# Perceiver block: cross-attention, rotary causal self-attention and top-two expert feed-forward

A Trainium2 kernel in Tile, and a series of changes to it. Each change is traced through the code, then its result is given.

The kernel handles 16 batch elements with three generators per element: `scores` forms the cross-attention logits, `gather` weights the context by them, and `attend` runs rotary causal self-attention. `together` interleaves their steps, so that round `b` holds `attend(b)`, `gather(b + 1)` and `scores(b + 2)`; afterwards `experts` treats four elements per call. Precise matmuls split each operand into `hi` and `lo` F32R parts and add three products in a PSUM bank; the ScalarE copies `hi`, and the VectorE or GpSimd subtracts to get `lo`. Context arrives through `stage` tiles, which `Stream.get` loads two ahead. Order comes from tracked dependencies between tiles and from the slots of each tag, which are handed out in the order of first writes.

## The inputs

The reference program's inputs, by name, type and shape:

~~~text
x: float32 [16, 128, 512]
ctx_1024: float32 [16, 2048, 512]
L0_attn_Wq_down: float32 [512, 1024]
L0_attn_Wk_down: float32 [512, 1024]
L0_attn_Wv_down: float32 [512, 1024]
L0_attn_Wq_up_c: float32 [64, 16]
L0_attn_Wq_up_e: float32 [64, 16]
L0_attn_Wk_up_c: float32 [64, 16]
L0_attn_Wk_up_e: float32 [64, 16]
L0_attn_Wv_up: float32 [64, 32]
L0_attn_Wc: float32 [512, 512]
L0_ffn_Wr: float32 [8, 512]
L0_ffn_A: float32 [8, 64, 512]
L0_ffn_Bw: float32 [8, 512, 64]
~~~

## The kernel

This version passes the check below.

~~~python
import math
from contextlib import ExitStack
import numpy as np
import concourse.bass as bass
import concourse.tile as tile
from concourse import bacc, mybir
from concourse._compat import with_exitstack
from concourse.bass_utils import run_bass_kernel_spmd
F32 = mybir.dt.float32
F32R = mybir.dt.float32r
AF = mybir.ActivationFunctionType
ALU = mybir.AluOpType
AX = mybir.AxisListType
PSUM = bass.MemoryType.PSUM
DRAM = bass.MemoryType.DRAM
P = 128
B, S, V, D = 16, 128, 2048, 512
H, L, DH = 16, 64, 32
DE = DH // 2
E, R = 8, 64
KC = D // P
VC = V // 512
HC = H // 4
GB = 4
EPS = 1e-5
SCALE = 1.0 / math.sqrt(DH)
NEG = -1e30
C_ID, C_MASK, C_COS, C_SIN, C_RANK = 0, 128, 256, 272, 288
C_N = 296
POOL_T = (3, 7)
POOL_N = (3, 7)
AHEAD = 2
def constants():
    c = np.zeros((P, C_N), np.float32)
    c[:, C_ID : C_ID + P] = np.eye(P)
    c[:, C_MASK : C_MASK + P] = np.where(np.tril(np.ones((S, S), bool)), 0.0, NEG)
    inv = (1.0 / np.float32(10000.0) ** (np.arange(0, DE, 2, dtype=np.float32) / DE)).astype(np.float32)
    freqs = np.arange(S, dtype=np.float32)[:, None] * inv[None, :]
    emb = np.concatenate((freqs, freqs), axis=-1)
    c[:, C_COS : C_COS + DE] = np.cos(emb)
    c[:, C_SIN : C_SIN + DE] = np.sin(emb) * np.tile(np.array([-1.0, 1.0], np.float32), DE // 2)
    c[:, C_RANK : C_RANK + E] = np.arange(E, 0, -1)
    return c
class Split:
    def __init__(self, hi, lo):
        self.hi, self.lo = hi, lo
    def __getitem__(self, at):
        return Split(self.hi[at], self.lo[at])
    def flat(self, pattern):
        return Split(self.hi.rearrange(pattern), self.lo.rearrange(pattern))
@with_exitstack
def perceiver_block(ctx: ExitStack, tc: tile.TileContext, io: dict, out: bass.AP):
    nc = tc.nc
    const = ctx.enter_context(tc.tile_pool(name="const", bufs=1))
    sb = ctx.enter_context(tc.tile_pool(name="sb", bufs=1))
    ps = ctx.enter_context(tc.tile_pool(name="ps", bufs=1, space=PSUM))
    dram = ctx.enter_context(tc.tile_pool(name="dram", bufs=1, space=DRAM))
    BUFS = {
        "stage": 4, "ctxT_hi": 2, "ctxT_lo": 2, "ctx_hi": 2, "ctx_lo": 2, "sc": 2,
        "pT_hi": 2, "pT_lo": 2, "x": 3, "h": 1, "h1": 1, "hT_hi": 1, "hT_lo": 1, "hT1_hi": 1, "hT1_lo": 1, "x1": 2, "f2k": 3,
        "qk": 1, "qT_hi": 1, "qT_lo": 1, "att": 4, "aT": 2,
    }
    def new(tag, shape, name, dt=F32):
        return sb.tile(shape, dt, tag=tag, name=name, bufs=BUFS.get(tag, 2))
    PBUFS = {"sc": 2, "trB": 1, "av": 1, "tr": 2, "acc": 2}
    def bank(tag, name):
        return ps.tile([P, 512], F32, tag=tag, name=name, bufs=PBUFS[tag])
    def new_split(tag, shape, name):
        return Split(
            new(f"{tag}_hi", shape, f"{name}_hi", F32R), new(f"{tag}_lo", shape, f"{name}_lo", F32R)
        )
    def split(dst, src, low=None):
        nc.scalar.copy(dst.hi, src)
        (low or nc.vector).tensor_tensor(dst.lo, src, dst.hi.bitcast(F32), ALU.subtract)
    def product(acc, a, b, start, stop):
        nc.tensor.matmul(acc, a.hi, b.hi, start=start, stop=False)
        nc.tensor.matmul(acc, a.hi, b.lo, start=False, stop=False)
        nc.tensor.matmul(acc, a.lo, b.hi, start=False, stop=stop)
    cst = const.tile([P, C_N], F32, name="cst")
    nc.sync.dma_start(cst, io["consts"])
    ident = cst[:, C_ID : C_ID + P]
    mask = cst[:, C_MASK : C_MASK + S]
    mhalf = const.tile([P, 1], F32, name="mhalf")
    nc.gpsimd.memset(mhalf, -0.5)
    kb = Split(
        const.tile([P, HC, 4, S], F32R, name="kb_hi"), const.tile([P, HC, 4, S], F32R, name="kb_lo")
    )
    nc.gpsimd.memset(kb.hi.bitcast(F32), 0.0)
    nc.gpsimd.memset(kb.lo.bitcast(F32), 0.0)
    spill = dram.tile([B, S, D], F32, name="spill")
    w_r = const.tile([P, KC, E], F32, name="w_r")
    nc.gpsimd.dma_start(w_r, io["WrT"].rearrange("(c p) n -> p c n", p=P))
    def small(n, tag, name, parts=P):
        return new(tag, [parts, n], name)
    def layernorm(src, name, tag="h"):
        stats = small(6, "stats", f"st_{name}")
        nc.vector.bn_stats(stats, src)
        mv = small(2, "mv", f"mv_{name}")
        nc.vector.bn_aggr(mv, stats)
        rstd = small(1, "rstd", f"rs_{name}")
        nc.gpsimd.tensor_scalar_add(rstd, mv[:, 1:2], EPS)
        nc.gpsimd.tensor_tensor(rstd, rstd, mhalf, ALU.pow)
        h = new(tag, [P, D], f"h_{name}")
        nc.vector.tensor_scalar(h, src, mv[:, 0:1], rstd, ALU.subtract, ALU.mult)
        return h
    def turned(src, name, at=0, tag="tr"):
        tr = bank(tag, f"tr_{name}")
        for c in range(4):
            nc.tensor.transpose(
                tr[:, c * P : (c + 1) * P], src[:, at + c * P : at + (c + 1) * P], ident
            )
        return tr
    def blocks(tr):
        return tr.rearrange("p (c t) -> p c t", c=4)
    w = {}
    def load_weights():
        for n in "qkvc":
            w[n] = Split(
                const.tile([P, KC, D], F32R, name=f"w_{n}_hi", tag=f"w_{n}_hi", bufs=1),
                const.tile([P, KC, D], F32R, name=f"w_{n}_lo", tag=f"w_{n}_lo", bufs=1),
            ) if n != "c" else None
        ups = {}
        for n in "qkv":
            up = ups[n] = const.tile([P, 2 * DH], F32, name=f"up_{n}")
            nc.gpsimd.memset(up, 0.0)
            for j in range(2):
                rows, at = slice(j * L, (j + 1) * L), j * DH
                if n == "v":
                    nc.gpsimd.dma_start(up[rows, at : at + DH], io["Wv_up"])
                else:
                    nc.gpsimd.dma_start(up[rows, at : at + DE], io[f"W{n}_up_c"])
                    nc.gpsimd.dma_start(up[rows, at + DE : at + DH], io[f"W{n}_up_e"])
        for n in "qkv":
            down = []
            for g, part in enumerate(("hi", "lo")):
                t = const.tile([P, 4, D], F32, tag=f"w_c_{part}", name=f"down_{n}_{g}", bufs=1)
                nc.sync.dma_start(
                    t, io[f"W{n}_downT"][g * 512 : (g + 1) * 512].rearrange("(a p) c -> p a c", p=P)
                )
                down.append(t)
            yield
            for c in range(KC):
                fold = bank("acc", f"fold_{n}_{c}")
                for pair in range(H // 2):
                    nc.tensor.matmul(
                        fold[:, pair * 2 * DH : (pair + 1) * 2 * DH],
                        down[pair // 4][:, pair % 4, c * P : (c + 1) * P],
                        ups[n],
                        start=True,
                        stop=True,
                    )
                split(w[n][:, c, :], fold)
                yield
        w["c"] = Split(
            const.tile([P, KC, D], F32R, name="w_c_hi", tag="w_c_hi", bufs=1),
            const.tile([P, KC, D], F32R, name="w_c_lo", tag="w_c_lo", bufs=1),
        )
        for i in range(2):
            t = new("stage", [P, 2, D], f"wc_{i}")
            nc.sync.dma_start(t, io["Wc"].rearrange("(c p) n -> p c n", p=P)[:, 2 * i : 2 * i + 2])
            split(w["c"][:, 2 * i : 2 * i + 2, :], t)
        yield
    class Stream:
        def __init__(self, tag, source, pool_parts):
            self.tag, self.source, self.pool_parts = tag, source, pool_parts
            self.ready, self.n = {}, 0
        def get(self, k):
            while self.n < min(k + 1 + AHEAD, 2 * VC * B):
                i = self.n
                t = new("stage", [P, 2, 512], f"{self.tag}_st_{i}")
                nc.sync.dma_start(t, self.source(*divmod(i, 2 * VC)))
                s = new_split(self.tag, [P, 2, 512], f"{self.tag}_{i}")
                split(s, t, nc.gpsimd if i % (2 * VC) in self.pool_parts else None)
                self.ready[i] = s
                self.n += 1
            return self.ready.pop(k)
    def source_T(b, i):
        v, half = divmod(i, 2)
        return io["ctxT"][b, half * 256 : (half + 1) * 256, v * 512 : (v + 1) * 512].rearrange(
            "(c p) n -> p c n", p=P
        )
    def source_N(b, i):
        return io["ctx"][b, i * 256 : (i + 1) * 256].rearrange("(j p) d -> p j d", p=P)
    stream_T = Stream("ctxT", source_T, POOL_T)
    stream_N = Stream("ctx", source_N, POOL_N)
    state, tokens = {}, {}
    def scores(b):
        x = new("x", [P, D], f"x_{b}")
        nc.sync.dma_start(x, io["x"][b])
        h = layernorm(x, f"1_{b}", "h1")
        hT = new_split("hT1", [P, KC, S], f"hT1_{b}")
        split(hT, blocks(turned(h, f"1_{b}", 0, "trB")))
        yield
        sc = new("sc", [P, V], f"sc_{b}")
        mx = small(VC, "mx", f"mx_{b}")
        for v in range(VC):
            acc = bank("sc", f"psc_{b}_{v}")
            for half in range(2):
                ct = stream_T.get((b * VC + v) * 2 + half)
                for j in range(2):
                    c = 2 * half + j
                    product(acc, hT[:, c, :], ct[:, j, :], c == 0, c == KC - 1)
                if half == 1:
                    nc.vector.tensor_scalar(
                        sc[:, v * 512 : (v + 1) * 512], acc, 1.0, None, ALU.mult, ALU.max,
                        accum_out=mx[:, v : v + 1],
                    )
                yield
        nm = small(1, "nm", f"nm_{b}")
        nc.vector.tensor_reduce(nm, mx, AX.X, ALU.max, negate=True)
        den = small(1, "den", f"den_{b}")
        nc.scalar.activation(sc, sc, AF.Exp, bias=nm, accum_out=den)
        rden = small(1, "rden", f"rden_{b}")
        nc.vector.reciprocal(rden, den)
        state[b] = (x, sc, rden)
        yield
    def gather(b):
        x, sc, rden = state.pop(b)
        def turn(v):
            pT = new_split("pT", [P, 4, P], f"pT_{b}_{v}")
            split(pT, blocks(turned(sc, f"p_{b}_{v}", v * 512, "trB")))
            return pT
        acc = bank("av", f"av_{b}")
        ahead = turn(0)
        yield
        for v in range(VC):
            now = ahead
            for half in range(2):
                ct = stream_N.get((b * VC + v) * 2 + half)
                for j in range(2):
                    n = 2 * half + j
                    product(
                        acc, now[:, n, :], ct[:, j, :],
                        v == 0 and n == 0, v == VC - 1 and n == 3,
                    )
                if half == 0 and v + 1 < VC:
                    ahead = turn(v + 1)
                yield
        x1 = new("x1", [P, D], f"x1_{b}")
        nc.vector.scalar_tensor_tensor(x1, acc, rden, x, ALU.mult, ALU.add)
        tokens[b] = x1
        yield
    def attend(b):
        x1 = tokens.pop(b)
        h = layernorm(x1, f"2_{b}")
        hT = new_split("hT", [P, KC, S], f"hT2_{b}")
        yield
        split(hT, blocks(turned(h, f"2_{b}")))
        yield
        qk = new("qk", [P, 2, D], f"qk_{b}")
        vv = new("f2k", [P, D], f"vv_{b}")
        for i, n in enumerate("qkv"):
            acc = bank("acc", f"{n}_{b}")
            for c in range(KC):
                product(acc, hT[:, c, :], w[n][:, c, :], c == 0, c == KC - 1)
                if c == 1:
                    yield
            nc.scalar.copy(vv if n == "v" else qk[:, i, :], acc)
            if n == "k":
                e = qk.rearrange("p i (h f) -> p (i h) f", f=DH)[:, :, DE:]
                rot = new("f2k", [P, 2 * H, DE], f"rot_{b}")
                for odd in range(2):
                    nc.gpsimd.tensor_tensor(
                        rot[:, :, odd::2],
                        e[:, :, 1 - odd :: 2],
                        cst[:, None, C_SIN + odd : C_SIN + DE : 2].to_broadcast([P, 2 * H, DE // 2]),
                        ALU.mult,
                    )
                nc.vector.tensor_tensor(
                    e, e, cst[:, None, C_COS : C_COS + DE].to_broadcast([P, 2 * H, DE]), ALU.mult
                )
                nc.vector.tensor_tensor(e, e, rot, ALU.add)
            yield
        qT = new_split("qT", [P, HC, S], f"qT_{b}")
        split(qT, blocks(turned(qk[:, 0, :], f"q_{b}")))
        kT = blocks(turned(qk[:, 1, :], f"k_{b}"))
        for j in range(4):
            rows = slice(j * DH, (j + 1) * DH)
            split(kb[rows, :, j, :], kT[rows])
        yield
        nmx = small(H, "nmx", f"nmx_{b}")
        sm = small(H, "sm", f"sm_{b}")
        rsm = small(H, "rsm", f"rsm_{b}")
        atts = []
        for c in range(HC):
            acc = bank("acc", f"pss_{b}_{c}")
            product(acc, qT[:, c, :], kb[:, c].flat("p h t -> p (h t)"), True, True)
            att = new("att", [P, 4, S], f"att_{b}_{c}")
            hs = slice(4 * c, 4 * c + 4)
            for i in range(4):
                nc.vector.tensor_tensor_reduce(
                    att[:, i, :], acc[:, i * S : (i + 1) * S], mask, 1.0, -3e38, ALU.add, ALU.max,
                    accum_out=nmx[:, 4 * c + i : 4 * c + i + 1],
                )
            nc.vector.tensor_scalar_mul(nmx[:, hs], nmx[:, hs], -SCALE)
            for i in range(4):
                at = 4 * c + i
                nc.scalar.activation(
                    att[:, i, :], att[:, i, :], AF.Exp,
                    bias=nmx[:, at : at + 1], scale=SCALE, accum_out=sm[:, at : at + 1],
                )
            nc.vector.reciprocal(rsm[:, hs], sm[:, hs])
            nc.gpsimd.tensor_tensor(
                att, att, rsm[:, hs, None].to_broadcast([P, 4, S]), ALU.mult
            )
            atts.append(att)
            yield
        acc = bank("acc", f"y_{b}")
        for c in range(HC):
            aT = new("aT", [P, 4, S], f"aT_{b}_{c}")
            nc.scalar.copy(
                aT, blocks(turned(atts[c].rearrange("p h t -> p (h t)"), f"a_{b}_{c}"))
            )
            for j in range(4):
                at = c * P + j * DH
                nc.tensor.matmul(
                    acc[j * DH : (j + 1) * DH, c * P : (c + 1) * P],
                    vv[:, at : at + DH], aT[:, j, :], start=True, stop=True,
                )
            yield
        yT = new_split("hT", [P, HC, S], f"yT_{b}")
        split(yT, blocks(acc))
        acc = bank("acc", f"o_{b}")
        yield
        for c in range(HC):
            product(acc, yT[:, c, :], w["c"][:, c, :], c == 0, c == HC - 1)
        x2 = new("f2k", [P, D], f"x2_{b}")
        nc.vector.tensor_tensor(x2, acc, x1, ALU.add)
        nc.gpsimd.dma_start(spill[b], x2)
        yield
    def load_experts():
        for n, tag, key in (("a", "ctxT", "AT"), ("b", "ctx", "BT")):
            w[n] = []
            for i in range(2):
                t = new("stage", [P, 2, D], f"w{n}_{i}")
                nc.sync.dma_start(t, io[key].rearrange("(c p) n -> p c n", p=P)[:, 2 * i : 2 * i + 2])
                s = new_split(tag, [P, 2, D], f"w_{n}_{i}")
                split(s, t)
                w[n].append(s)
    def experts(b0):
        hT = Split(
            new("sc", [P, KC, GB, S], f"hT3_hi_{b0}", F32R), new("sc", [P, KC, GB, S], f"hT3_lo_{b0}", F32R)
        )
        first = small(KC * GB, "first", f"first_{b0}")
        res = []
        for g in range(GB):
            x2 = new("x", [P, D], f"x3_{b0}_{g}")
            nc.sync.dma_start(x2, spill[b0 + g])
            h = layernorm(x2, f"3_{b0}_{g}")
            r = new("att", [P, D], f"res_{b0}_{g}")
            nc.gpsimd.tensor_tensor(r, x2, h, ALU.add)
            res.append(r)
            split(hT[:, :, g, :], blocks(turned(h, f"3_{b0}_{g}")))
            yield
        first = first.rearrange("p (c g) -> p c g", c=KC)
        nc.gpsimd.tensor_tensor(
            first, hT.hi[:, :, :, 0].bitcast(F32), hT.lo[:, :, :, 0].bitcast(F32), ALU.add
        )
        lg = bank("tr", f"lg_{b0}")
        for c in range(KC):
            nc.tensor.matmul(
                lg[:GB, :E], first[:, c, :], w_r[:, c, :], start=(c == 0), stop=(c == KC - 1)
            )
        def tiny(n, tag):
            return new(f"g_{tag}", [GB, n], f"g_{tag}_{b0}")
        rank = cst[:GB, C_RANK : C_RANK + E]
        z = tiny(E, "z")
        nc.vector.tensor_copy(z, lg[:GB, :E])
        top, best = [], []
        for n in range(2):
            m, key, k, one = tiny(1, f"m{n}"), tiny(E, f"key{n}"), tiny(1, f"k{n}"), tiny(E, f"one{n}")
            nc.vector.tensor_reduce(m, z, AX.X, ALU.max)
            nc.vector.scalar_tensor_tensor(key, z, m, rank, ALU.is_equal, ALU.mult)
            nc.vector.tensor_reduce(k, key, AX.X, ALU.max)
            nc.vector.tensor_scalar(one, rank, k, None, ALU.is_equal)
            top.append(m)
            best.append(one)
            if n == 0:
                rest = tiny(E, "rest")
                nc.vector.scalar_tensor_tensor(rest, one, -3e38, z, ALU.mult, ALU.add)
                z = rest
        nm, ex, dn = tiny(1, "nm"), tiny(1, "ex"), tiny(1, "dn")
        nc.vector.tensor_scalar_mul(nm, top[0], -1.0)
        nc.scalar.activation(ex, top[1], AF.Exp, bias=nm)
        nc.vector.tensor_scalar_add(dn, ex, 1.0)
        nc.vector.reciprocal(dn, dn)
        gate = tiny(E, "gate")
        nc.vector.scalar_tensor_tensor(gate, best[1], ex, best[0], ALU.mult, ALU.add)
        wide = new("x1", [GB, E, R], f"wide_{b0}")
        nc.vector.tensor_scalar(wide, gate[:, :, None].to_broadcast([GB, E, R]), dn, None, ALU.mult)
        yield
        gp = bank("tr", f"gp_{b0}")
        for m in range(KC):
            nc.tensor.matmul(
                gp[:, m * GB : (m + 1) * GB],
                wide.rearrange("b e r -> b (e r)")[:, m * P : (m + 1) * P],
                ident[:GB, :GB],
                start=True,
                stop=True,
            )
        gT = small(KC * GB, "gT", f"gT_{b0}")
        nc.vector.tensor_copy(gT, gp[:, : KC * GB])
        mid = []
        for m in range(KC):
            if m % 2 == 0:
                pair = Split(
                    new("stage", [P, 2, GB, S], f"mid_hi_{b0}_{m}", F32R),
                    new("stage", [P, 2, GB, S], f"mid_lo_{b0}_{m}", F32R),
                )
            acc = bank("sc", f"mid_{b0}_{m}")
            for c in range(KC):
                product(
                    acc,
                    w["a"][c // 2][:, c % 2, m * P : (m + 1) * P],
                    hT[:, c].flat("p g t -> p (g t)"),
                    c == 0,
                    c == KC - 1,
                )
            gated = new("f2k", [P, GB, S], f"gated_{b0}_{m}")
            nc.vector.tensor_tensor(
                gated,
                acc.rearrange("p (g t) -> p g t", g=GB),
                gT[:, m * GB : (m + 1) * GB, None].to_broadcast([P, GB, S]),
                ALU.mult,
            )
            split(pair[:, m % 2], gated)
            mid.append(pair[:, m % 2])
            yield
        for g in range(GB):
            acc = bank("acc", f"ffn_{b0}_{g}")
            for m in range(KC):
                product(acc, mid[m][:, g, :], w["b"][m // 2][:, m % 2, :], m == 0, m == KC - 1)
            o = new("x1", [P, D], f"out_{b0}_{g}")
            nc.vector.tensor_tensor(o, acc, res[g], ALU.add)
            nc.gpsimd.dma_start(out[b0 + g], o)
            yield
    def together(*parts):
        parts = [[g, n, 0] for g, n in parts]
        while parts:
            p = min(parts, key=lambda p: (p[2] + 0.5) / p[1])
            p[2] += 1
            if next(p[0], parts) is parts:
                parts.remove(p)
    def drain(g):
        for _ in g:
            pass
    folding = load_weights()
    together((scores(0), 10), (folding, 16))
    together((scores(1), 10), (gather(0), 10))
    for b in range(B):
        parts = [(attend(b), 20)]
        if b + 1 < B:
            parts.append((gather(b + 1), 10))
        if b + 2 < B:
            parts.append((scores(b + 2), 10))
        together(*parts)
        if b == B - 2:
            load_experts()
    for b0 in range(0, B, GB):
        drain(experts(b0))
def kernel(**inputs):
    def laid(a):
        return np.ascontiguousarray(a)
    p = {k.removeprefix("L0_attn_").removeprefix("L0_ffn_"): np.asarray(v) for k, v in inputs.items()}
    arrays = {
        "x": laid(p["x"]),
        "ctx": laid(p["ctx_1024"]),
        "ctxT": laid(p["ctx_1024"].transpose(0, 2, 1)),
        "Wq_downT": laid(p["Wq_down"].T),
        "Wk_downT": laid(p["Wk_down"].T),
        "Wv_downT": laid(p["Wv_down"].T),
        "Wq_up_c": laid(p["Wq_up_c"]),
        "Wq_up_e": laid(p["Wq_up_e"]),
        "Wk_up_c": laid(p["Wk_up_c"]),
        "Wk_up_e": laid(p["Wk_up_e"]),
        "Wv_up": laid(p["Wv_up"]),
        "Wc": laid(p["Wc"]),
        "WrT": laid(p["Wr"].T),
        "AT": laid(p["A"].reshape(E * R, D).T),
        "BT": laid(p["Bw"].transpose(0, 2, 1).reshape(E * R, D)),
        "consts": constants(),
    }
    nc = bacc.Bacc("TRN2", target_bir_lowering=False, num_devices=1)
    io = {
        n: nc.dram_tensor(f"in_{n}_dram", a.shape, F32, kind="ExternalInput").ap()
        for n, a in arrays.items()
    }
    out = nc.dram_tensor("out_0_dram", (B, S, D), F32, kind="ExternalOutput").ap()
    with tile.TileContext(nc) as tc:
        perceiver_block(tc, io, out)
    r = run_bass_kernel_spmd(nc, [{f"in_{n}_dram": a for n, a in arrays.items()}], core_ids=[0])
    return r.results[0]["out_0_dram"]
~~~

## The check

Each version is built for the chip and then run in the instruction-level simulator with its race detector on. The run must end, and the outputs must be finite and agree with the reference within bounds. A version can fail by a data race (a PSUM bank conflict among them), a semaphore race, a deadlock, NaN or inf, wrong values, a read of memory that it has not written, or a refusal by the build. The simulator fills memory that was never written with NaN and refuses most reads of bytes that still belong to an earlier tile. Tile gives a tile its slot at its first write; tiles of one tag take their slots in the order in which the code first writes them, while other ready work may be reordered; a deadlock over slots is found when the kernel is built.

## Change 1, to the kernel above

~~~diff
--- before.py
+++ after.py
@@ -362,7 +362,7 @@
                 lg[:GB, :E], first[:, c, :], w_r[:, c, :], start=(c == 0), stop=(c == KC - 1)
             )
         def tiny(n, tag):
-            return new(f"g_{tag}", [GB, n], f"g_{tag}_{b0}")
+            return sb.tile([GB, n], F32, tag=f"g_{tag}", name=f"g_{tag}_{b0}", bufs=1)
         rank = cst[:GB, C_RANK : C_RANK + E]
         z = tiny(E, "z")
         nc.vector.tensor_copy(z, lg[:GB, :E])
@@ -386,10 +386,10 @@
         nc.vector.reciprocal(dn, dn)
         gate = tiny(E, "gate")
         nc.vector.scalar_tensor_tensor(gate, best[1], ex, best[0], ALU.mult, ALU.add)
-        wide = new("x1", [GB, E, R], f"wide_{b0}")
+        wide = new("hT1_lo", [GB, E, R], f"wide_{b0}")
         nc.vector.tensor_scalar(wide, gate[:, :, None].to_broadcast([GB, E, R]), dn, None, ALU.mult)
         yield
-        gp = bank("tr", f"gp_{b0}")
+        gp = bank("av", f"gp_{b0}")
         for m in range(KC):
             nc.tensor.matmul(
                 gp[:, m * GB : (m + 1) * GB],
~~~

The change gives each `g_` tile of `experts` one slot, moves `wide` from tag `x1` to `hT1_lo`, and moves `gp` from bank tag `tr` to `av`. Two things are to be checked: whether every single-slot `g_` tile has had its last read before the next call of `experts` writes its successor, and whether the `hT1_lo` and `av` slots are free when `wide` and `gp` are first written.

The 14 `g_` tags are written and read inside one call of `experts`. `z` is last read by `rest`, `rest` by `key1`, `m0` by `nm`, `m1` and `nm` by `ex`, and `one0`, `one1` and `ex` by `gate`. `gate` and `dn` are last read by the `tensor_scalar` that writes `wide`. No such read needs a `g_` tile of a later call, and the calls are drained one after another, so each slot is released before its successor is written.

The last `hT1_lo` tile of `scores` belongs to `scores(15)` in round 13, whose products free it. `wide` has 8 × 64 floats, 2 KiB per partition, as [P, KC, S] has. Its only readers are the four `gp` matmuls.

The one `av` bank was last held by `av_15`, which `x1_15` reads in round 14. Each `gp` matmul has `start=True`; by the Trainium skill (PSUM — Partial Sum Buffer) that clears bits and leaves data, and no column accumulates. `gT` copies exactly the 16 written columns and frees the bank for the next call.

Verdict: it passes the check.

Result: the version passed the check.

## Change 2, to the kernel above

~~~diff
--- before.py
+++ after.py
@@ -56,13 +56,16 @@
     ps = ctx.enter_context(tc.tile_pool(name="ps", bufs=1, space=PSUM))
     dram = ctx.enter_context(tc.tile_pool(name="dram", bufs=1, space=DRAM))
     BUFS = {
-        "stage": 4, "ctxT_hi": 2, "ctxT_lo": 2, "ctx_hi": 2, "ctx_lo": 2, "sc": 2,
-        "pT_hi": 2, "pT_lo": 2, "x": 3, "h": 1, "h1": 1, "hT_hi": 1, "hT_lo": 1, "hT1_hi": 1, "hT1_lo": 1, "x1": 2, "f2k": 3,
-        "qk": 1, "qT_hi": 1, "qT_lo": 1, "att": 4, "aT": 2,
+        "yT_hi": 1, "yT_lo": 1,
+        "stage": 4, "ctx_hi": 5, "ctx_lo": 5, "sc": 2,
+        "pT_hi": 2, "pT_lo": 2, "x": 2, "h": 1, "h1": 1, "hT_hi": 1, "hT_lo": 1, "hT1_hi": 1, "hT1_lo": 1, "x1": 3, "f2k": 2, "vv": 2,
+        "qk": 1, "qT_hi": 1, "qT_lo": 1, "att": 3, "aT": 2,
     }
     def new(tag, shape, name, dt=F32):
         return sb.tile(shape, dt, tag=tag, name=name, bufs=BUFS.get(tag, 2))
-    PBUFS = {"sc": 2, "trB": 1, "av": 1, "tr": 2, "acc": 2}
+    PBUFS = {
+        "yT_hi": 1, "yT_lo": 1,
+        "sc": 2, "trB": 1, "av": 1, "tr": 2, "acc": 2}
     def bank(tag, name):
         return ps.tile([P, 512], F32, tag=tag, name=name, bufs=PBUFS[tag])
     def new_split(tag, shape, name):
@@ -85,11 +88,9 @@
     kb = Split(
         const.tile([P, HC, 4, S], F32R, name="kb_hi"), const.tile([P, HC, 4, S], F32R, name="kb_lo")
     )
-    nc.gpsimd.memset(kb.hi.bitcast(F32), 0.0)
-    nc.gpsimd.memset(kb.lo.bitcast(F32), 0.0)
     spill = dram.tile([B, S, D], F32, name="spill")
+    rest_of = dram.tile([B, S, D], F32, name="rest_of")
     w_r = const.tile([P, KC, E], F32, name="w_r")
-    nc.gpsimd.dma_start(w_r, io["WrT"].rearrange("(c p) n -> p c n", p=P))
     def small(n, tag, name, parts=P):
         return new(tag, [parts, n], name)
     def layernorm(src, name, tag="h"):
~~~

The change resizes several tags in `BUFS`, adds entries to `BUFS` and `PBUFS`, declares `rest_of`, and deletes the memsets of `kb` and the load of `w_r`. Two things are to be checked: whether the slots of `att` suffice for the tiles that `attend` and `experts` hold at once, and whether every element of `kb` and `w_r` that a matmul reads has been written.

`attend` holds four `att` tiles against three slots, but `att_0` is last read by its own transposes, which need no `att_3`. In `experts`, `res_3` waits for the add of `out_0`, which needs `hT` and `mid` but not `res_3`. Three slots close no circle.

`split(kb[rows, :, j, :], kT[rows])` writes 4 of the 16 row-by-`j` blocks, and the `pss` matmul reads all 16. Nothing writes `w_r`, which the `lg` matmul reads. Both are reads of unwritten memory, but the build has to lay out the pools first.

The layout decides. `ctx_hi` and `ctx_lo` take 5 × 4 KiB each, 40 KiB, while `Stream` still allocates `ctxT` under its own tag with the default two slots, 16 KiB. With `stage` 16, `sc` 16, `pT` 8 and 44 KiB for the other large tags, `sb` needs 140 KiB before its small tiles. `const` holds about 82 KiB, 80 of them in `w` and `kb`. The Trainium skill (SBUF — State Buffer) gives about 208 KiB usable, which leaves about 126. The pool `sb` does not fit.

Verdict: the build refuses it.

Result: the version was refused by the build.

~~~text
ValueError: Not enough space for pool "sb" with 141.9375 kb per partition, max_allocated=0 in MemoryType.SB. There was 125.78125 kb per partition left
  Pool allocated at kernel.py:55
  line 491, in kernel: perceiver_block(tc, io, out)
~~~

## Change 3, to the kernel above

~~~diff
--- before.py
+++ after.py
@@ -57,7 +57,7 @@
     dram = ctx.enter_context(tc.tile_pool(name="dram", bufs=1, space=DRAM))
     BUFS = {
         "stage": 4, "ctxT_hi": 2, "ctxT_lo": 2, "ctx_hi": 2, "ctx_lo": 2, "sc": 2,
-        "pT_hi": 2, "pT_lo": 2, "x": 3, "h": 1, "h1": 1, "hT_hi": 1, "hT_lo": 1, "hT1_hi": 1, "hT1_lo": 1, "x1": 2, "f2k": 3,
+        "pT_hi": 2, "pT_lo": 2, "x": 3, "h": 1, "h1": 1, "hT_hi": 1, "hT_lo": 1, "hT1_hi": 1, "hT1_lo": 1, "x1": 3, "f2k": 2, "vv": 2,
         "qk": 1, "qT_hi": 1, "qT_lo": 1, "att": 4, "aT": 2,
     }
     def new(tag, shape, name, dt=F32):
~~~

The change gives tag `x1` three slots and `f2k` two, and adds a `BUFS` entry `vv`. Two things are to be checked: whether the `f2k` tiles `rot`, `vv`, `x2` and `gated` can each obtain a slot without waiting on a release that itself waits on them, and whether the resized tags still fit in SBUF beside the other tiles.

In `attend` the first writes under `f2k` come in the order `rot`, `vv`, `x2`: `vv` is created early but written only by the `nc.scalar.copy` after the third projection. `rot` is last read by `nc.vector.tensor_tensor(e, e, rot, ALU.add)`, which needs `qk` and no other `f2k` tile. `vv` is last read by the matmuls into `y`, which need `aT`. `x2` takes the slot of `rot`, and is freed by its store to `spill`. The next `rot` takes the slot of `vv`, whose readers do not need `x2`.

In `experts` each `gated` is written from a bank and `gT`, and freed by the two halves of its `split`, so two slots alternate. No release of an `f2k` tile waits for a later one.

Each `x1` and `f2k` slot is 2 KiB: [P, D], [P, 2 * H, DE] and [GB, E, R] all come to 512 floats per partition. One slot more and one fewer leave the total as it was, about 122 KiB, and `vv` is no tag that any `new` call uses, so it takes no space.

Verdict: it passes the check.

Result: the version passed the check.

## Change 4, to the kernel above

~~~diff
--- before.py
+++ after.py
@@ -218,9 +218,9 @@
         x, sc, rden = state.pop(b)
         def turn(v):
             pT = new_split("pT", [P, 4, P], f"pT_{b}_{v}")
-            split(pT, blocks(turned(sc, f"p_{b}_{v}", v * 512, "trB")))
+            split(pT, blocks(turned(sc, f"p_{b}_{v}", v * 512)))
             return pT
-        acc = bank("av", f"av_{b}")
+        acc = bank("acc", f"av_{b}")
         ahead = turn(0)
         yield
         for v in range(VC):
@@ -283,7 +283,7 @@
         rsm = small(H, "rsm", f"rsm_{b}")
         atts = []
         for c in range(HC):
-            acc = bank("acc", f"pss_{b}_{c}")
+            acc = bank("sc", f"pss_{b}_{c}")
             product(acc, qT[:, c, :], kb[:, c].flat("p h t -> p (h t)"), True, True)
             att = new("att", [P, 4, S], f"att_{b}_{c}")
             hs = slice(4 * c, 4 * c + 4)
~~~

The change moves the transposes of `gather` to bank tag `tr`, its accumulator to `acc`, and the `pss` tiles of `attend` to `sc`. Two things are to be checked: whether the two `acc` slots serve `attend` while `gather` holds its accumulator, and whether `psc` and `pss` tiles, taking the two `sc` slots in code order, are always released without a circular wait.

`av` holds one `acc` slot from the second step of `gather` until `x1` reads it. Beside it `attend` writes `q`, `k`, `v`, `y`, `o` in turn: three are emptied by `nc.scalar.copy`, `y` by `split(yT, blocks(acc))`, `o` by the add into `x2`. No such read needs `av` or a later `acc` tile, so one slot serves all five.

With weights 20 and 10, first writes of a round under `sc` run `psc` 0, `psc` 1, `pss` 0, `pss` 1, `psc` 2, `pss` 2, `pss` 3, `psc` 3. Each `pss` is emptied by four `tensor_tensor_reduce` calls into one of four `att` slots. Each `psc` is emptied by `tensor_scalar` once its `ctxT` tiles have arrived.

Those share `stage` with the `ctx` tiles, which `gather` frees through `turn`. Under `tr` the order is `turn(0)`, `2_b`, `turn(1)`, `turn(2)`, `q`, `k`, `turn(3)`, and only then the transposes of `atts`. Thus no `tr` tile of its round that `gather` waits behind depends on a `pss`; the next round's `turn(0)` does stand behind the transposes of `atts`, but their `pss` tiles need only `stage` tiles written before the first `ctx` tile of that next element. So `psc` 2 completes while `pss` 2 and 3 use the other slot.

Verdict: it passes the check.

Result: the version passed the check.

## Change 5, on top of change 4

~~~diff
--- before.py
+++ after.py
@@ -57,12 +57,12 @@
     dram = ctx.enter_context(tc.tile_pool(name="dram", bufs=1, space=DRAM))
     BUFS = {
         "stage": 4, "ctxT_hi": 2, "ctxT_lo": 2, "ctx_hi": 2, "ctx_lo": 2, "sc": 2,
-        "pT_hi": 2, "pT_lo": 2, "x": 3, "h": 1, "h1": 1, "hT_hi": 1, "hT_lo": 1, "hT1_hi": 1, "hT1_lo": 1, "x1": 2, "f2k": 3,
+        "pT_hi": 2, "pT_lo": 2, "x": 3, "h": 1, "hT_hi": 2, "hT_lo": 2, "x1": 2, "f2k": 3,
         "qk": 1, "qT_hi": 1, "qT_lo": 1, "att": 4, "aT": 2,
     }
     def new(tag, shape, name, dt=F32):
         return sb.tile(shape, dt, tag=tag, name=name, bufs=BUFS.get(tag, 2))
-    PBUFS = {"sc": 2, "trB": 1, "av": 1, "tr": 2, "acc": 2}
+    PBUFS = {"tr": 3, "sc": 2, "acc": 3}
     def bank(tag, name):
         return ps.tile([P, 512], F32, tag=tag, name=name, bufs=PBUFS[tag])
     def new_split(tag, shape, name):
@@ -92,7 +92,7 @@
     nc.gpsimd.dma_start(w_r, io["WrT"].rearrange("(c p) n -> p c n", p=P))
     def small(n, tag, name, parts=P):
         return new(tag, [parts, n], name)
-    def layernorm(src, name, tag="h"):
+    def layernorm(src, name):
         stats = small(6, "stats", f"st_{name}")
         nc.vector.bn_stats(stats, src)
         mv = small(2, "mv", f"mv_{name}")
@@ -100,11 +100,11 @@
         rstd = small(1, "rstd", f"rs_{name}")
         nc.gpsimd.tensor_scalar_add(rstd, mv[:, 1:2], EPS)
         nc.gpsimd.tensor_tensor(rstd, rstd, mhalf, ALU.pow)
-        h = new(tag, [P, D], f"h_{name}")
+        h = new("h", [P, D], f"h_{name}")
         nc.vector.tensor_scalar(h, src, mv[:, 0:1], rstd, ALU.subtract, ALU.mult)
         return h
-    def turned(src, name, at=0, tag="tr"):
-        tr = bank(tag, f"tr_{name}")
+    def turned(src, name, at=0):
+        tr = bank("tr", f"tr_{name}")
         for c in range(4):
             nc.tensor.transpose(
                 tr[:, c * P : (c + 1) * P], src[:, at + c * P : at + (c + 1) * P], ident
@@ -187,9 +187,9 @@
     def scores(b):
         x = new("x", [P, D], f"x_{b}")
         nc.sync.dma_start(x, io["x"][b])
-        h = layernorm(x, f"1_{b}", "h1")
-        hT = new_split("hT1", [P, KC, S], f"hT1_{b}")
-        split(hT, blocks(turned(h, f"1_{b}", 0, "trB")))
+        h = layernorm(x, f"1_{b}")
+        hT = new_split("hT", [P, KC, S], f"hT1_{b}")
+        split(hT, blocks(turned(h, f"1_{b}")))
         yield
         sc = new("sc", [P, V], f"sc_{b}")
         mx = small(VC, "mx", f"mx_{b}")
~~~

The change merges tags `h1` into `h` and `hT1` into `hT`, gives `hT` two slots, and replaces the bank tags by `tr`, `sc` and `acc`. Two things are to be checked: whether the two `hT` slots serve `hT1`, `hT2` and `yT` together, and whether the one `h` slot passes between `attend` and `scores` without a circular wait through the order of `tr` tiles.

A round writes `hT` tiles in the order `hT1` of `scores`, `hT2`, `yT`. `hT1` keeps one slot through the scores; `hT2` is freed by the last product for `v`, and `yT` takes that slot. Two slots cover the three uses.

Round 0 runs `attend(0)`, `gather(1)` and `scores(2)` with weights 20, 10 and 10. `together` takes `attend` at 0.5/20, then `gather` and `scores` at 0.5/10, then `attend` again at 1.5/20. So `h_2_0` is written before `h_1_2`, while under `tr` the order is the first turn of `gather(1)`, `tr_1_2`, `tr_2_0`.

The one `h` slot is held by `h_2_0`, and `h_1_2` waits for it. `h_2_0` is freed by its transposes, which write `tr_2_0`. That first write stands behind `tr_1_2`, whose transposes read `h_1_2`. The circle is closed; three `tr` banks do not help, since order bars `tr_2_0`, not a lack of slots. Without `hT1` the `ctxT` slots stay held; `q_0` lacks `hT2`, and `av_1` stands behind `q_0` under `acc`, so the `ctx` slots and then `stage` stay held too.

Verdict: it deadlocks.

Result: the version deadlocked.

~~~text
DeadlockException: Deadlock detected!
Tile ctx_10_hi_735 (needed by I-737, InstTensorCopy from kernel.py::73) is waiting for a slot of tag 'ctx_hi' of pool 'sb' (bufs=2); all of that tag's slots are held by ctx_8_hi_633, ctx_9_hi_658.
Tile ctxT_18_hi_759 (needed by I-761, InstTensorCopy from kernel.py::73) is waiting for a slot of tag 'ctxT_hi' of pool 'sb' (bufs=2); all of that tag's slots are held by ctxT_16_hi_621, ctxT_17_hi_645.
Tile h_1_2_706 (needed by I-707, InstTensorScalarPtr from kernel.py::104) is waiting for a slot of tag 'h' of pool 'sb' (bufs=1); all of that tag's slots are held by h_2_0_683.
Tile ctx_st_12_827 (needed by I-828, InstDMACopy from kernel.py::171) is waiting for a slot of tag 'stage' of pool 'sb' (bufs=4); all of that tag's slots are held by ctxT_st_18_757, ctxT_st_19_795, ctx_st_10_733, ctx_st_11_783.
[cut]
~~~

## Change 6, to the kernel above

~~~diff
--- before.py
+++ after.py
@@ -88,6 +88,7 @@
     nc.gpsimd.memset(kb.hi.bitcast(F32), 0.0)
     nc.gpsimd.memset(kb.lo.bitcast(F32), 0.0)
     spill = dram.tile([B, S, D], F32, name="spill")
+    rest_of = dram.tile([B, S, D], F32, name="rest_of")
     w_r = const.tile([P, KC, E], F32, name="w_r")
     nc.gpsimd.dma_start(w_r, io["WrT"].rearrange("(c p) n -> p c n", p=P))
     def small(n, tag, name, parts=P):
@@ -169,7 +170,7 @@
                 i = self.n
                 t = new("stage", [P, 2, 512], f"{self.tag}_st_{i}")
                 nc.sync.dma_start(t, self.source(*divmod(i, 2 * VC)))
-                s = new_split(self.tag, [P, 2, 512], f"{self.tag}_{i}")
+                s = new_split("ctx", [P, 2, 512], f"{self.tag}_{i}")
                 split(s, t, nc.gpsimd if i % (2 * VC) in self.pool_parts else None)
                 self.ready[i] = s
                 self.n += 1
@@ -183,7 +184,7 @@
         return io["ctx"][b, i * 256 : (i + 1) * 256].rearrange("(j p) d -> p j d", p=P)
     stream_T = Stream("ctxT", source_T, POOL_T)
     stream_N = Stream("ctx", source_N, POOL_N)
-    state, tokens = {}, {}
+    state, tokens, heads = {}, {}, {}
     def scores(b):
         x = new("x", [P, D], f"x_{b}")
         nc.sync.dma_start(x, io["x"][b])
~~~

The change makes both streams allocate their split tiles under tag `ctx`, and adds an unused DRAM tile `rest_of` and an unused dictionary `heads`. Two things are to be checked: whether tiles of `stream_T` and `stream_N`, prefetched by `AHEAD` into two shared slots, are always released without a circular wait, and whether both streams have released `ctx` when `load_experts` writes the `BT` tiles there.

`get(k)` writes tiles up to k + 2, then the products of tile k run, and those need no later tile. `stage` tiles are written in the same merged order as `ctx` tiles, so a wait for `stage` is a wait for earlier `ctx` tiles, or for the two `wc` tiles, which need no `ctx` tile. The oldest tile held is therefore usable, if its other operand needs no later one.

The risk lies where prefetching crosses into the next call. While `scores(1)` and `gather(0)` run, the merged order ends T16, N8, T17, N9, counting each stream's tiles from 0. T16 needs `hT1_2`, which waits for `x_2`, for the `hT1` slot that the products through T15 free, and under `trB` for the first turn of `gather(1)`, which needs `sc_1` and a `pT` slot freed by earlier N tiles. N8 needs `sc_1`, hence the products through T15; T15 was written one step before T16. So T16 and N8 can hold both slots, each is freed by its own products, and T17 and N9 follow. Later rounds put the N tile first, and the T tile needed is still earlier.

`load_experts` follows round 14 in code, after all 128 `get` calls of each stream. For a `ctx` slot its two `BT` tiles wait only for the last products. The `AT` tiles find `ctxT` never used. `rest_of` and `heads` are never accessed.

Verdict: it passes the check.

Result: the version passed the check.

## Change 7, to the kernel above

~~~diff
--- before.py
+++ after.py
@@ -114,6 +114,8 @@
         return tr.rearrange("p (c t) -> p c t", c=4)
     w = {}
     def load_weights():
+        nc.gpsimd.memset(kb.hi.bitcast(F32), 0.0)
+        nc.gpsimd.memset(kb.lo.bitcast(F32), 0.0)
         for n in "qkvc":
             w[n] = Split(
                 const.tile([P, KC, D], F32R, name=f"w_{n}_hi", tag=f"w_{n}_hi", bufs=1),
@@ -126,10 +128,10 @@
             for j in range(2):
                 rows, at = slice(j * L, (j + 1) * L), j * DH
                 if n == "v":
-                    nc.gpsimd.dma_start(up[rows, at : at + DH], io["Wv_up"])
+                    nc.sync.dma_start(up[rows, at : at + DH], io["Wv_up"])
                 else:
-                    nc.gpsimd.dma_start(up[rows, at : at + DE], io[f"W{n}_up_c"])
-                    nc.gpsimd.dma_start(up[rows, at + DE : at + DH], io[f"W{n}_up_e"])
+                    nc.sync.dma_start(up[rows, at : at + DE], io[f"W{n}_up_c"])
+                    nc.sync.dma_start(up[rows, at + DE : at + DH], io[f"W{n}_up_e"])
         for n in "qkv":
             down = []
             for g, part in enumerate(("hi", "lo")):
@@ -169,7 +171,7 @@
                 i = self.n
                 t = new("stage", [P, 2, 512], f"{self.tag}_st_{i}")
                 nc.sync.dma_start(t, self.source(*divmod(i, 2 * VC)))
-                s = new_split(self.tag, [P, 2, 512], f"{self.tag}_{i}")
+                s = new_split("ctx", [P, 2, 512], f"{self.tag}_{i}")
                 split(s, t, nc.gpsimd if i % (2 * VC) in self.pool_parts else None)
                 self.ready[i] = s
                 self.n += 1
~~~

The change adds two `kb` memsets in `load_weights`, issues the `up` loads from `nc.sync`, and allocates both streams' split tiles under tag `ctx`. Two things are to be checked: whether the memsets of `kb` and `up` are ordered before the later writes into those tiles, and whether `stream_T` and `stream_N` can share the two `ctx` slots, with prefetching, without a circular wait.

The first step of `load_weights` issues both `kb` memsets, within the first `together` call. `split(kb[rows, :, j, :], kT[rows])` first runs in `attend(0)`, two calls later, and overlaps them, so the tracked dependency on the tile orders it after them. The 12 of 16 blocks it never writes stay zero. For each `up`, `nc.gpsimd.memset(up, 0.0)` precedes its two or four loads in code. These now issue from another engine, but they overwrite bytes of the memset, so a semaphore wait stands between. The `fold` matmuls read `ups[n]` after both.

For `ctx`, first writes follow the merged order of the two streams' `get` calls. Products of tile k need only earlier products of their stream, a PSUM bank, and `hT` or `now`. `hT` comes from `x`, in an `hT1` slot that earlier products of `scores` free, and its transposes stand under `trB` behind turns of `gather` that need earlier tiles only. `now` comes from `sc`, finished by the previous `scores` tiles, all written under `ctx` before the first tile that `gather` prefetches for that element. The older of two held tiles is thus always consumed without needing a later one. `stage` follows the same order, and the two `wc` tiles in it need no `ctx` tile. `load_experts` writes its `BT` tiles after the last `get`.

Verdict: it passes the check.

Result: the version passed the check.
